# A change to a kernel

A Trainium2 kernel in raw Bass. Each change is traced through the code before it is run; then its result is given, and at the end why.

## The inputs

From the reference program:

~~~python
kernel_name = 'mk_gnn_resnorm_d4_gnn_r32_e7ddc2'
~~~

The reference program's inputs, by name, type and shape:

~~~text
x: float32 [3125, 96]
src: int32 [50000]
dst: int32 [50000]
edge_attr_32: float32 [50000, 32]
edge_weight: float32 [50000]
L1_gnn_W0: float32 [2, 96, 96]
L1_gnn_b0: float32 [2, 96]
L1_gnn_W1: float32 [2, 96, 96]
L1_gnn_b1: float32 [2, 96]
L1_gnn_W2: float32 [2, 192, 96]
L1_gnn_b2: float32 [2, 96]
L3_gnn_W1_msg: float32 [96, 96]
L3_gnn_W1_edge: float32 [32, 96]
L3_gnn_W1_root: float32 [96, 96]
L3_gnn_b1: float32 [96]
L3_gnn_W2_msg: float32 [96, 96]
L3_gnn_W2_edge: float32 [32, 96]
L3_gnn_W2_root: float32 [96, 96]
L3_gnn_b2: float32 [96]
~~~

## The kernel

This version passes the check below. Parts that the changes do not touch are left out, as marked.

~~~python
from contextlib import ExitStack, contextmanager
import concourse.bass as bass
from concourse import mybir
F32 = mybir.dt.float32
F16 = mybir.dt.float16
BF16 = mybir.dt.bfloat16
I32 = mybir.dt.int32
ALU = mybir.AluOpType
ACT = mybir.ActivationFunctionType
AX = mybir.AxisListType
RMAX = bass.bass_isa.ReduceOp.max
P = 128
# ... lines 13 to 19 stand in the diff
MORE = -(-T // 8) * 8
SLOTS = NW + MORE
SG = -(-SLOTS // P)
FG = NW // P
KEYS = NB * W
SPLIT = (0, 131, 261, T)
PARTS = len(SPLIT) - 1
MB = NB + PARTS
STEPS, ALPHA = 16, 0.1
GROUP = 4
# ... lines 30 to 42 stand in the diff
ECN = 2 * STEPS
# ... lines 44 to 51 stand in the diff
def stage(nc, tag):
    used = []
    def sem(name):
        used.append(nc.alloc_semaphore(f"{name}_{tag}"))
        return used[-1]
    with ExitStack() as c:
        yield c, sem
    nc.clear_and_free_semaphores(used)
    nc.all_engine_barrier()
class Names:
# ... lines 62 to 64 left out
        self.eng, self.sem, self.n = eng, sem, 0
# ... lines 66 to 69 left out
def carver(at):
    flat, at_byte = at.rearrange("p i n -> p (i n)"), [0]
    def take(name, shape, dtype):
        count = 1
        for n in shape[1:]:
            count *= n
        size = 2 if dtype == F16 else 4
        start = at_byte[0] // 2
        at_byte[0] += -(-count * size // 64) * 64
        assert at_byte[0] <= 2 * flat.shape[1]
        part = flat[0:shape[0], start:start + count * size // 2]
        part = part if dtype == F16 else part.bitcast(dtype)
        return part.rearrange("p (a b) -> p a b", b=shape[2]) if len(shape) == 3 else part
    return take
def bc_mid(ap, n):
    return ap.unsqueeze(1).to_broadcast([ap.shape[0], n, ap.shape[1]])
def blocks_of(ap):
    return ap.rearrange("p (i f) -> p i f", f=D)
# ... lines 88 to 123 left out
def prepare(nc, m, d):
    with stage(nc, "prepare") as (c, sem):
        sb = carver(m.at[:])
        dsti, srci = sb("dsti", [P, T], I32), sb("srci", [P, T], I32)
# ... lines 128 to 147 left out
        spread, srcs, headr = sem("places_spread"), sem("sources_loaded"), sem("heads_read")
        ahead, unset = sem("streams_before_loaded"), sem("first_stream_set")
# ... lines 150 to 162 left out
        slots, rows, offs = sem("slot_rows"), sem("slot_edges"), sem("offsets_stored")
# ... lines 164 to 166 left out
        def _(sp):
            sp.dma_start(dsti[:], d.dst_s).then_inc(edges, 16)
            sp.dma_start(srci[:], d.src_s).then_inc(srcs, 16)
            sp.dma_start(m.w[:], d.w_s).then_inc(srcs, 16)
            sp.wait_ge(unset, 1)
            sp.dma_start(prevs[1:P, 0:1], d.dst_s[0:P - 1, T - 1:T], allow_slow_non_contiguous=True).then_inc(ahead, 16)
# ... lines 173 to 177 left out
            sp.dma_start(srow[:], d.ptr.rearrange("(a n) -> a n", a=1).to_broadcast([P, 16 * NB])).then_inc(read, 16)
# ... lines 179 to 187 left out
        def _(g):
# ... lines 189 to 192 left out
            for k in range(SG):
                nc.gpsimd.indirect_dma_start(dg[:, k, :], None, d.dst_rows,
                                             bass.IndirectOffsetOnAxis(ti[:, k:k + 1], 0)).then_inc(rows, 16)
                nc.gpsimd.indirect_dma_start(sg[:, k, :], None, d.src_rows,
                                             bass.IndirectOffsetOnAxis(ti[:, k:k + 1], 0)).then_inc(rows, 16)
            g.wait_ge(rows, 32 * SG)
        @b.vector
        def _(v):
# ... lines 201 to 228 left out
            v.sem_inc(lowr, 1)
# ... lines 230 to 318 left out
        def _(a):
# ... lines 320 to 327 left out
        def _(pe):
            pe.wait_ge(consts, 1)
            nc.tensor.matmul(m.ps[:, 0, 0:NB], zero16[:], zero16[:, 0:NB], start=True, stop=False,
                             skip_group_check=True).then_inc(zeroed, 1)
            pe.wait_ge(zeroed, 1)
            pe.sem_inc(free, 2)
            for k in range(T // TURN):
                for h, (a, n) in enumerate(((0, HALF[0]), (HALF[0], HALF[1]))):
                    pe.wait_ge(lows, 2 * k + h + 1)
                    for j in range(a, a + n):
                        mm = nc.tensor.matmul(m.ps[:, 0, 0:NB], onelo[:, j, :],
# ... lines 339 to 347 left out
            for k in range(SG):
                nc.tensor.transpose(m.ps[:, 4 + k // 4, (k % 4) * P:(k % 4 + 1) * P], rel[:, k, :], m.ident[:])
                mm = nc.tensor.transpose(m.ps[:, 6 + k // 4, (k % 4) * P:(k % 4 + 1) * P], lof[:, k, :], m.ident[:])
            mm.then_inc(turned, 1)
def build_counts(nc, m, d):
    with stage(nc, "build") as (c, sem):
        sb = lambda n, s, t: c.enter_context(nc.sbuf_tensor(n, s, t))
# ... lines 355 to 361 left out
        onehot, product = sem("onehots"), sem("slot_products")
        copied, added = sem("pairs_copied"), sem("slots_added")
# ... lines 364 to 390 left out
            def onehots(s):
                if s >= RING:
                    v.wait_ge(product, s - RING + 1)
                nc.vector.tensor_scalar(onekey[:, s % RING, :], m.row16[:, 0:KEYS], m.keyT[:, s:s + 1], None,
                                        ALU.is_equal)
                nc.vector.tensor_scalar(oneplace[:, s % RING, :], m.row16[:, 0:P], m.lowT[:, s:s + 1], None,
                                        ALU.is_equal).then_inc(onehot, 1)
# ... lines 398 to 422 left out
def count_product(nc, m, parts, blk, bank, before=None):
# ... lines 424 to 426 left out
        mm = nc.tensor.matmul(m.ps[:, bank, 0:2 * D], m.at[:, s, blk * P:(blk + 1) * P], parts[:, s, :],
                              start=(s == 0), stop=(s == NB - 1))
# ... lines 429 to 431 left out
        sb = lambda n, s, t: c.enter_context(nc.sbuf_tensor(n, s, t))
        parts = sb("parts", [P, 2, NB, 2 * D], F16)
# ... lines 434 to 439 left out
        un, scl = sb("un0", [P, 1], F32), sb("scl0", [P, 1], F32)
        chain, mx, amx, ready = sem("l0_chain"), sem("g_max"), sem("g_max_all"), sem("g_parts")
        prod, taken, high = sem("l0_products"), sem("l0_product_taken"), sem("high_part")
# ... lines 443 to 543 left out
def sage(nc, m, d, layer):
    with stage(nc, f"l1_{layer}") as (c, sem):
        sb = lambda n, s, t: c.enter_context(nc.sbuf_tensor(n + f"_{layer}", s, t))
# ... lines 547 to 551 left out
        parts = sb("nbparts", [P, NB, 2 * D], F16)
# ... lines 553 to 556 left out
        un, scl = sb("un1", [P, 1], F32), sb("scl1", [P, 1], F32)
        wl, chain = sem("sage_weights"), sem("sage_chain")
        turned, xcp, nbd, hsd = sem("x_turned"), sem("xT_copied"), sem("nb_product"), sem("hs_product")
        nbc, hsc, outd, outc = sem("nb_copied"), sem("hs_copied"), sem("self_out"), sem("self_out_taken")
        mx, amx, ready = sem("nb_max"), sem("nb_max_all"), sem("nb_parts")
        prod, aggc, aggt, aggtc = sem("agg_product"), sem("agg_copied"), sem("agg_turned"), sem("aggT_copied")
        outb, outbc, half = sem("agg_out"), sem("agg_out_taken"), sem("agg_half")
# ... lines 564 to 576 left out
        def _(g):
# ... lines 578 to 580 left out
        def _(a):
            for g in range(NG + 1):
# ... lines 583 to 588 left out
                if g >= 1:
# ... lines 590 to 595 left out
                    nc.scalar.activation(hsT[:, q % 2, 0:n], m.ps[0:D, 4 + q % 2, 0:n], ACT.Identity,
                                         bias=b1[:]).then_inc(hsc, 1)
# ... lines 598 to 606 left out
        def _(v):
# ... lines 608 to 660 left out
        def _(pe):
            for g in range(NG + 2):
# ... lines 663 to 669 left out
                if 1 <= g <= NG:
# ... lines 671 to 679 left out
                    for j in range(n):
                        mm = nc.tensor.matmul(m.ps[:, 2 + q % 2, j * D:(j + 1) * D], xT[:, q % 2, j * P:(j + 1) * P],
                                              w0[:], start=True, stop=True)
                    mm.then_inc(nbd, 1)
                if g >= 2:
# ... lines 685 to 688 left out
                    for j in range(n):
                        mm = nc.tensor.matmul(m.ps[:, 6 + q % 2, j * D:(j + 1) * D], hsT[:, q % 2, j * P:(j + 1) * P],
# ... lines 691 to 693 left out
            for i in range(NB + 2):
                if i < NB:
                    if i >= 4:
                        pe.wait_ge(aggc, i - 3)
                    count_product(nc, m, parts, i, i % 4).then_inc(prod, 1)
                if 1 <= i <= NB:
# ... lines 700 to 703 left out
                    nc.tensor.transpose(m.ps[0:D, 4 + q % 2, 0:P], agg[:, q % 2, :], m.ident[:]).then_inc(aggt, 1)
# ... lines 705 to 711 left out
def weighted_sum(nc, m, d):
    with stage(nc, "l2") as (c, sem):
        sb = lambda n, s, t: c.enter_context(nc.sbuf_tensor(n, s, t))
        R, CW = 6, 512
# ... lines 716 to 726 left out
        eld, wl = sem("edges_loaded3"), sem("conv_weights")
        srcti, srctf = sb("srcti", [P, T], I32), sb("srctf", [P, T], F32)
        srct = sb("srct", [P, T], F16)
# ... lines 730 to 733 left out
        used, farg = sem("weights_used"), sem("carried_x_gathered")
        whole, wided, wided_v = sem("sums_done"), sem("sums_copied"), sem("sums_copied_v")
# ... lines 736 to 738 left out
        def _(sp):
            rows = d.mt.rearrange("(k p a) -> p k a", p=P, a=NP)
            sp.dma_start(d.xt.rearrange("(i p) f -> p i f", p=P), m.x[:]).then_inc(xst, 16)
            for k in range(MB):
                if k >= R:
                    sp.wait_ge(used, k - R + 1)
                sp.dma_start(mt[:, k % R, :], rows[:, k, :]).then_inc(fetched[k % R], 16)
# ... lines 746 to 748 left out
                if k == R + 1:
                    sp.wait_ge(stm, 1)
                    sp.dma_start(d.srct.rearrange("(p c) -> p c", p=P), srct[:]).then_inc(sts, 16)
# ... lines 752 to 754 left out
        def _(g):
            g.wait_ge(xst, 16)
            for q in range(PARTS):
                nc.gpsimd.indirect_dma_start(far[:, q, :], None, d.xt,
                                             bass.IndirectOffsetOnAxis(m.carried[:, q:q + 1], 0)).then_inc(farg, 16)
            g.wait_ge(farg, 16 * PARTS)
        @b.vector
        def _(v):
# ... lines 763 to 793 left out
            nc.vector.tensor_scalar(srct[:], srctf[:], -float(MID), None, ALU.add).then_inc(stm, 1)
# ... lines 795 to 799 left out
            v.wait_ge(whole, 1)
# ... lines 801 to 810 left out
        def _(a):
            a.dma_start(m.srci[:], d.src_s).then_inc(wl, 16)
            for k in range(2):
                a.dma_start(m.wmr[:, k, 0:D], d.Wmsg[k]).then_inc(wl, 16)
                a.dma_start(m.wmr[:, k, D:2 * D], d.Wroot[k]).then_inc(wl, 16)
                for l in range(LIMBS):
                    a.dma_start(m.we[l * DE:(l + 1) * DE, k, :], d.Wedge[k]).then_inc(wl, 16)
                a.dma_start(m.bias[:, k, :], d.bias[k].rearrange("(a f) -> a f", a=1).to_broadcast([P, D])).then_inc(wl, 16)
            a.wait_ge(whole, 1)
            for q, n in CUTS[0::2]:
                nc.scalar.activation(wide[:, q:q + n], m.ps[0:D, q // CW, 0:n], ACT.Copy).then_inc(wided, 1)
            a.wait_ge(wl, 144 + 32 * (LIMBS - 1))
            square_root(nc, a, m, 6, m.st2[:])
        @b.tensor
        def _(pe):
            for k in range(MB):
                pe.wait_ge(fetched[k % R], 16 * (k // R) + 16)
                if k == NB:
                    pe.wait_ge(farg, 16 * PARTS)
                    pe.wait_ge(rep, 1)
                    nc.tensor.matmul(m.ps[0:D, 7, 0:P], mrep[:], m.ident[:], start=True, stop=True).then_inc(rowd, 1)
                rows = m.x[:, k, :] if k < NB else far[:, k - NB, :]
                for a, n in CUTS:
                    mm = nc.tensor.matmul(m.ps[0:D, a // CW, 0:n], rows, mt[:, k % R, a:a + n], start=(k == 0),
                                          stop=(k == MB - 1))
                mm.then_inc(used, 1)
            pe.wait_ge(used, MB)
            pe.sem_inc(whole, 1)
# ... lines 839 to 848 left out
class TableSems:
    def __init__(self, sem):
        self.turned, self.xcp = sem("x_turned"), sem("xT_copied")
        self.yd, self.yc = sem("y_product"), sem("y_copied")
def table_products(nc, pe, m, q, x, w, base, ready=None):
    for g in range(NG + 1):
        if g < NG:
            a, n = GROUPS[g]
# ... lines 857 to 860 left out
            for j in range(n):
                tr = nc.tensor.transpose(m.ps[0:D, 5 + g % 2, j * P:(j + 1) * P], x[:, a + j, :], m.ident[:])
            tr.then_inc(q.turned, 1)
        if g >= 1:
            p, (a, n) = g - 1, GROUPS[g - 1]
            pe.wait_ge(q.xcp, base + p + 1)
            if p >= 2:
                pe.wait_ge(q.yc, base + p - 1)
            for j in range(n):
                mm = nc.tensor.matmul(m.ps[:, p % 2, j * D:(j + 1) * D], m.xT[:, (a + j) * P:(a + j + 1) * P], w,
                                      start=True, stop=True)
            mm.then_inc(q.yd, 1)
def table_turned(nc, a_, m, q, base):
    for g, (a, n) in enumerate(GROUPS):
        a_.wait_ge(q.turned, base + g + 1)
        nc.scalar.activation(m.xT[:, a * P:(a + n) * P], m.ps[0:D, 5 + g % 2, 0:n * P], ACT.Copy).then_inc(q.xcp, 1)
def table_copy(nc, v, m, q, base, g):
    a, n = GROUPS[g]
    v.wait_ge(q.yd, base + g + 1)
    nc.vector.tensor_reduce(m.ymax[:, g:g + 1], m.ps[:, g % 2, 0:n * D], AX.X, ALU.max, apply_absolute_value=True)
    nc.vector.tensor_copy(m.ytab[:, a:a + n, :], blocks_of(m.ps[:, g % 2, 0:n * D])).then_inc(q.yc, 1)
# ... lines 882 to 969 stand in the diff
                sp.dma_start(out.rearrange("(i p) f -> p i f", p=P), m.x[:]).then_inc(ost, 16)
                sp.wait_ge(ost, 16)
        @b.gpsimd
        def _(g):
# ... lines 974 to 988 stand in the diff
            for r in rgd:
# ... lines 990 to 1058 stand in the diff
                    table_copy(nc, v, m, q, 0, g)
                v.wait_ge(q.yc, NG)
            do(nc.vector.tensor_reduce(gm[:], m.ymax[:], AX.X, ALU.max))
# ... lines 1062 to 1131 stand in the diff
            nc.vector.tensor_tensor_scan(carT[:, 1:P], m.mrow[:, 0:P - 1], lastT[:, 0:P - 1], -BIG,
# ... lines 1133 to 1146 stand in the diff
                do(nc.vector.tensor_tensor(rg[:, blk, :], rg[:, blk, :], cg[:, blk, :], ALU.max))
                do(nc.vector.tensor_tensor(rg[:, blk, :], rg[:, blk, :], bc_last(some[:, blk], D), ALU.mult))
                do(nc.vector.tensor_tensor(rg[:, blk, :], rg[:, blk, :], root[:, blk, :], ALU.add))
                do(nc.vector.scalar_tensor_tensor(m.y[:, blk, :], rg[:, blk, :], 0.01, rg[:, blk, :], ALU.mult,
                                                  ALU.max))
                if layer == 0:
                    v.sem_inc(ydone, 1)
                    while sum(GROUPS[copied]) <= g * ENDS:
                        table_copy(nc, v, m, q, NG, copied)
                        copied += 1
                if layer == 1:
                    do(nc.vector.tensor_tensor(m.y[:, blk, :], m.y[:, blk, :], m.x[:, blk, :], ALU.add))
                    centre(nc, do, m, m.y, rg, blk)
            if layer == 0:
                for g in range(copied, NG):
                    table_copy(nc, v, m, q, NG, g)
                v.wait_ge(q.yc, 2 * NG)
            if layer == 1:
                scale_by_deviation(nc, v, do, m, m.x, m.y, 7)
                v.sem_inc(res, 1)
        @b.tensor
# ... lines 1168 to 1173 stand in the diff
                for j in range(n):
# ... lines 1175 to 1239 stand in the diff
                    i = g * ENDS + j
                    mm = nc.tensor.matmul(m.ps[:, g, j * D:(j + 1) * D], m.sel[:, i * P:(i + 1) * P], carr[:],
                                          start=True, stop=True)
                mm.then_inc(cgd, 1)
            if layer == 0:
                table_products(nc, pe, m, q, m.y, m.wmr[:, 1, 0:D], NG,
                               lambda i: pe.wait_ge(ydone, i // ENDS + 1))
def program(nc, x, src_s, dst_s, w_s, src_rows, dst_rows, eaT, src_t, W0, b0, W1, b1, W2, b2,
            Wm1, We1, Wr1, c1, Wm2, We2, Wr2, c2, out):
# ... lines 1249 to 1253 left out
    d.Wmsg, d.Wedge, d.Wroot, d.bias = [Wm1, Wm2], [We1, We2], [Wr1, Wr2], [c1, c2]
    d.ptr, d.off = dram("ptr", [16 * NB], F32), dram("off", [SG * P], I32)
    d.mt = dram("weight_matrix", [MB * P * NP], F32)
    d.xt, d.yt = dram("x_table", [NP, D], F32), dram("y_table", [NP, D], F32)
    d.eas = dram("edge_limbs", [LIMBS, DE, T, P], BF16)
    d.run, d.srct = dram("run_max", [EP, D], F32), dram("sources_by_tile", [EP], F16)
    with ExitStack() as c:
        sb = lambda n, s, t: c.enter_context(nc.sbuf_tensor(n, s, t))
        m = Names()
        m.ps = c.enter_context(nc.psum_tensor("ps", [P, 8, 512], F32))
        m.x = sb("x_sb", [P, NB, D], F32)
        m.row, m.row16, m.col = sb("row", [P, 256], F32), sb("row16", [P, 256], F16), sb("col", [P, 1], F32)
        m.ident, m.ident16 = sb("ident", [P, P], F32), sb("ident16", [P, P], F16)
        m.upper, m.neglow16 = sb("upper", [P, P], F32), sb("neglow16", [P, P], F16)
        m.ones, m.ones16 = sb("ones", [P, P], F32), sb("ones16", [P, P], F16)
# ... lines 1269 to 1274 left out
        m.before, m.carried = sb("before", [P, PARTS], F32), sb("carried", [P, PARTS], I32)
        with ExitStack() as with_at:
            m.at = with_at.enter_context(nc.sbuf_tensor("at", [P, NB, NP], F16))
# ... lines 1278 to 1290 left out
        m.srci = sb("srci_sb", [P, T], I32)
        m.brk = sb("brk", [P, T], F32)
        m.mrow = sb("mrow", [D, P], F32)
        m.endi, m.streami = sb("endi", [P, NB], I32), sb("streami", [P, NB], I32)
        m.sel = sb("stream_selector", [P, NP], F32)
        m.xT, m.ytab = sb("xT_sb", [D, NP], F32), sb("ytab", [P, NB, D], F32)
        m.wmr, m.we = sb("w_msg_root", [D, 2, 2 * D], F32), sb("w_edge", [LIMBS * DE, 2, D], F32)
        m.bias = sb("conv_bias", [P, 2, D], F32)
        m.last_stream = sb("last_stream", [P, NB], F32)
        m.nocarry, m.some = sb("nocarry", [P, NB], F32), sb("some", [P, NB], F32)
        m.shift, m.unshift = sb("shift", [P, NB], F32), sb("unshift", [P, NB], F32)
# ... lines 1302 to 1305 left out
def kernel(x, src, dst, edge_attr_32, edge_weight, L1_gnn_W0, L1_gnn_b0, L1_gnn_W1, L1_gnn_b1, L1_gnn_W2,
# ... lines 1307 to 1311 left out
    def padded(a, rows, value=0):
# ... lines 1313 to 1317 left out
    ea = padded(edge_attr_32, EP).reshape(P, T, DE)
# ... lines 1319 to 1330 left out
    for name, a in arrays.items():
        a = np.ascontiguousarray(a)
        feeds["in_" + name] = a
        args.append(nc.dram_tensor("in_" + name, a.shape, mybir.dt.from_np(a.dtype), kind="ExternalInput").ap())
    args.append(nc.dram_tensor("out", (NP, D), F32, kind="ExternalOutput").ap())
    program(nc, *args)
    got = run_bass_kernel_spmd(nc, [feeds], core_ids=[0])
    return got.results[0]["out"][:N]
~~~

## The check

Each version is built for the chip and then run in the instruction-level simulator with its race detector on. The run must end, and the outputs must be finite and agree with the reference within bounds. A version can fail by a data race, a semaphore race, a deadlock, NaN or inf, wrong values, a read of memory that it has not written, or a refusal by the build. The simulator fills memory that was never written with NaN and refuses most reads of bytes that still belong to an earlier tile.

## Change 1, to the kernel above

~~~diff
--- before.py
+++ after.py
@@ -13,7 +13,8 @@
 N, D, E, DE = 3125, 96, 50000, 32
 NB = -(-N // P)
 NP = NB * P
-T = -(-E // P)
+TURN = 28
+T = -(-E // (P * TURN)) * TURN
 EP = T * P
 W = 8
 NW = -(-N // (2 * W)) * 2
@@ -30,13 +31,16 @@
 GROUPS = [(a, min(GROUP, NB - a)) for a in range(0, NB, GROUP)]
 NG = len(GROUPS)
 ENDS = 5
-HALF = (9, 8)
-TURN = sum(HALF)
-assert T % TURN == 0
+HALF = (TURN // 2, TURN // 2)
 TN = T // TURN
-PICKED = (0, 3, 6, 9, 12)
-NPK = len(PICKED)
-PK = NPK * P
+PICKS = 8
+PBANKS = PICKS // 2
+EBANKS = 8 - PBANKS
+PK = PICKS * P
+EGROUPS = [(a, min(5, TURN - a)) for a in range(PICKS, TURN, 5)]
+NEG = len(EGROUPS)
+ESTART = {a: e for e, (a, n) in enumerate(EGROUPS)}
+STORES = ((0, EGROUPS[2][0]), (EGROUPS[2][0], TURN - EGROUPS[2][0]))
 MID = 1600
 BY_ACT = (1, 5, 8, 12, 15, 19, 22)
 LIMBS = 3
@@ -44,8 +48,6 @@
 EC = DE * EP // P // ECN
 BY_DVE = tuple(b for b in range(NB) if b not in BY_ACT)
 SPLIT_B = 13
-REST = tuple(j for j in range(TURN) if j not in PICKED)
-NR = len(REST)
 EPS = 1e-5
 BIG = 1.0e30
 @contextmanager
@@ -882,88 +884,60 @@
 def edge_conv(nc, m, d, layer, out):
     with stage(nc, f"conv_{layer}") as (c, sem):
         sb = lambda n, s, t: c.enter_context(nc.sbuf_tensor(n + f"_c{layer}", s, t))
-        root = sb("root", [P, NB, D], F32)
-        ea = sb("ea", [LIMBS * DE, TURN, P], BF16)
+        root, scaledy = sb("root", [P, NB, D], F32), sb("y_scaled", [P, NB, D], F32)
+        ea = sb("ea", [LIMBS * DE, 2, TURN, P], BF16)
         wl, wrest = sb("w_limbs", [LIMBS * DE, LIMBS, D], BF16), sb("w_rest", [LIMBS * DE, D], F32)
-        rows, pairs = sb("rows", [P, TURN, D], F32), sb("picked_pairs", [P, NPK, 2, D], F32)
-        eap = sb("ea_picked", [LIMBS * DE, NPK, P], BF16)
-        run = sb("run", [P, TURN, D], F32)
-        whole = sb("whole_messages", [P, 4, D], F32)
-        slot = [j % 3 for j in range(TURN - 1)] + [3]
+        msg, pairs = sb("messages", [P, 2, TURN, D], F32), sb("picked_pairs", [P, PICKS, 2, D], F32)
         carT, carr, lastT = sb("carT", [D, P], F32), sb("carr", [P, D], F32), sb("lastT", [D, P], F32)
-        rg, cg = sb("rg", [P, NB, D], F32), sb("cg", [P, NB, D], F32)
         parts = sb("yparts", [P, NB, 2 * D], F16)
         hot = sb("source_onehots", [P, NB, PK], F16)
-        srcb, gap = sb("sources_spread", [P, 2, NPK, P], F16), sb("source_gaps", [P, PK], F16)
+        after = carver(hot[:])
+        rg, cg, qrep = after("rg", [P, NB, D], F32), after("cg", [P, NB, D], F32), after("stream_rep", [P, NB, P], F32)
+        srcb, gap = sb("sources_spread", [P, 2, PICKS, P], F16), sb("source_gaps", [P, PK], F16)
         gm, ga, wm = sb("gmc", [P, 1], F32), sb("gac", [P, 1], F32), sb("wmax", [LIMBS * DE, 1], F32)
         un, scl = sb("unc", [P, 1], F32), sb("sclc", [P, 1], F32)
         some = sb("some_unscaled", [P, NB], F32)
         q, chain, ydone = TableSems(sem), sem("conv_chain"), sem("ends_done")
-        mx, amx, scaled = sem("y_max"), sem("y_max_all"), sem("y_scaled")
-        split, wscaled = sem("y_parts"), sem("edge_weights_scaled")
+        mx, amx, scales, scaled = sem("y_max"), sem("y_max_all"), sem("scale_known"), sem("y_scaled")
+        highs, split, wscaled = sem("y_high_parts"), sem("y_parts"), sem("edge_weights_scaled")
         yst, eal = sem("y_stored"), [sem("ea_a"), sem("ea_b")]
-        got = {j: sem(f"row_{j}_gathered") for j in range(TURN) if j not in PICKED}
+        got = [[sem(f"rows_{side}_{g}_gathered") for g in range(NEG)] for side in "ab"]
         srcl = [sem("sources_a_loaded"), sem("sources_b_loaded")]
         hotv, hota, gapd = sem("onehots_by_vector"), sem("onehots_by_scalar"), sem("gaps")
         used, closed, picked = sem("onehots_used"), sem("picked_terms_added"), sem("rows_picked")
-        eapl = sem("ea_picked_loaded")
-        runz = sem("run_cleared")
-        msg, ran, rst = sem("edge_terms"), sem("running_max"), [sem("run_a"), sem("run_b")]
-        summed = sem("messages_summed")
+        paired, seeded = sem("pairs_added"), sem("first_maximum_set")
+        terms, added, ran = sem("edge_terms"), sem("edge_terms_added"), sem("running_max")
+        rst = [[sem(f"run_{side}_{h}_stored") for h in range(2)] for side in "ab"]
         lt, sc, ct, cc = sem("last_turned"), sem("carries"), sem("carry_turned"), sem("carry_copied")
         rgd = [sem(f"ends_gathered_{g}") for g in range(NB // ENDS)]
         cgd, res, ost = sem("carries_selected"), sem("result"), sem("out_stored")
         rd, rc = sem("root_product"), sem("root_copied")
-        if layer == 0:
-            qrep = sb("stream_rep", [P, NB, P], F32)
-            spread, ends, seld = sem("streams_spread"), sem("streams_in_rows"), sem("selector_made")
+        spread, ends, seld = sem("streams_spread"), sem("streams_in_rows"), sem("selector_made")
         b = c.enter_context(nc.Block())
-        spans = ((0, HALF[0]), (HALF[0], HALF[1]))
-        EB = 3
+        by_vector, by_scalar = len(BY_DVE), len(BY_ACT)
         @b.sync
         def _(sp):
             rdram = d.run.rearrange("(p t) f -> p t f", t=T)
             limbs = d.eas.rearrange("l q t e -> (l q) t e")
-            def load_picked_ea(k):
-                of = limbs[:, bass.ds(k * TURN, 3 * NPK), :].rearrange("q (i s) e -> q i s e", s=3)[:, :, 0, :]
-                sp.dma_start(eap[:], of).then_inc(eapl, 16)
-            def load_ea(k, h):
-                a, n = spans[h]
-                sp.dma_start(ea[:, a:a + n, :], limbs[:, bass.ds(k * TURN + a, n), :]).then_inc(eal[h], 16)
+            def load_ea(k):
+                sp.dma_start(ea[:, k % 2, :, :], limbs[:, k * TURN:(k + 1) * TURN, :]).then_inc(eal[k % 2], 16)
             def store_run(k, h):
-                a, n = spans[h]
-                sp.dma_start(rdram[:, bass.ds(k * TURN + a, n), :], run[:, a:a + n, :]).then_inc(rst[h], 16)
-            load_picked_ea(0)
-            for h in range(2):
-                load_ea(0, h)
-            sp.wait_ge(runz, 1)
-            for h in range(2):
-                store_run(0, h)
+                a, n = STORES[h]
+                sp.dma_start(rdram[:, k * TURN + a:k * TURN + a + n, :], msg[:, k % 2, a:a + n, :]).then_inc(rst[k % 2][h], 16)
+            load_ea(0)
+            load_ea(1)
             sp.wait_ge(scaled, 1)
-            sp.dma_start(d.yt.rearrange("(i p) f -> p i f", p=P), m.ytab[:]).then_inc(yst, 16)
-            sp.wait_ge(closed, NPK)
-            load_picked_ea(1)
-            def turn(k, more, ahead):
-                if more:
-                    sp.wait_ge(msg, NR * k + NR // 2)
-                    load_ea(k + 1, 0)
-                sp.wait_ge(ran, TURN * k + (TURN + spans[1][0]))
+            sp.dma_start(d.yt.rearrange("(i p) f -> p i f", p=P), scaledy[:]).then_inc(yst, 16)
+            for k in range(TN):
+                sp.wait_ge(ran, TURN * k + STORES[1][0])
                 store_run(k, 0)
-                if more:
-                    sp.wait_ge(msg, NR * k + NR)
-                    load_ea(k + 1, 1)
-                if ahead:
-                    sp.wait_ge(closed, NPK * k + 2 * NPK)
-                    load_picked_ea(k + 2)
-                sp.wait_ge(ran, TURN * k + 2 * TURN)
+                if k + 2 < TN:
+                    sp.wait_ge(terms, NEG * k + NEG)
+                    load_ea(k + 2)
+                sp.wait_ge(ran, TURN * k + TURN)
                 store_run(k, 1)
-            with sp.Fori(0, TN // 2 - 1) as k:
-                turn(2 * k, True, True)
-                turn(2 * k + 1, True, True)
-            for k in range(TN - 3, TN):
-                turn(k, k < TN - 1, k < TN - 2)
-            for r in rst:
-                sp.wait_ge(r, 16 * TN + 16)
+            for r in rst[0] + rst[1]:
+                sp.wait_ge(r, 16 * (TN // 2))
             sp.wait_ge(yst, 16)
             if layer == 1:
                 sp.wait_ge(res, 1)
@@ -974,15 +948,20 @@
             g.wait_ge(mx, 1)
             nc.gpsimd.partition_all_reduce(ga[:], gm[:], P, RMAX).then_inc(amx, 1)
             g.wait_ge(yst, 16)
-            for t in range(T):
-                if t % TURN in PICKED:
-                    continue
-                if t >= TURN:
-                    g.wait_ge(summed, TURN + t - TURN + 1)
-                nc.gpsimd.indirect_dma_start(rows[:, t % TURN, :], None, d.yt,
-                                             bass.IndirectOffsetOnAxis(m.srci[:, t:t + 1], 0)).then_inc(got[t % TURN], 16)
-            for r in rst:
-                g.wait_ge(r, 16 * TN + 16)
+            for k in range(TN):
+                for e, (a, n) in enumerate(EGROUPS):
+                    for j in range(a, a + n):
+                        if k >= 2 and j == PICKS:
+                            g.wait_ge(rst[k % 2][0], 16 * (k // 2))
+                        if k >= 2 and j == STORES[1][0]:
+                            g.wait_ge(rst[k % 2][1], 16 * (k // 2))
+                        if k >= 1 and j == TURN - 1:
+                            g.wait_ge(ran, TURN * (k - 1) + 1)
+                        nc.gpsimd.indirect_dma_start(msg[:, k % 2, j, :], None, d.yt,
+                                                     bass.IndirectOffsetOnAxis(m.srci[:, k * TURN + j:k * TURN + j + 1],
+                                                                               0)).then_inc(got[k % 2][e], 16)
+            for r in rst[0] + rst[1]:
+                g.wait_ge(r, 16 * (TN // 2))
             for i in range(NB):
                 nc.gpsimd.indirect_dma_start(rg[:, i, :], None, d.run,
                                              bass.IndirectOffsetOnAxis(m.endi[:, i:i + 1], 0)).then_inc(rgd[i // ENDS], 16)
@@ -990,69 +969,65 @@
                 g.wait_ge(r, 16 * ENDS)
         @b.scalar
         def _(a_):
+            sources = d.srct.rearrange("(t e) -> t e", e=P)
+            def load_sources(k):
+                of = sources[k * TURN:k * TURN + PICKS, :]
+                a_.dma_start(srcb[:, k % 2, :, :], of.unsqueeze(0).to_broadcast([P, PICKS, P])).then_inc(srcl[k % 2], 16)
+            def onehots(k, blocks):
+                for b in blocks:
+                    n = BY_ACT.index(b)
+                    a_.wait_ge(srcl[k % 2], 16 * (k // 2) + 16)
+                    if k >= 1:
+                        a_.wait_ge(used, NB * (k - 1) + b + 1)
+                    nc.scalar.activation(gap[:], srcb[:, k % 2, :, :].rearrange("p i e -> p (i e)"), ACT.Abs,
+                                         bias=m.unshift[:, b:b + 1]).then_inc(gapd, 1)
+                    a_.wait_ge(gapd, by_scalar * k + n + 1)
+                    nc.scalar.activation(hot[:, b, :], gap[:], ACT.Relu, bias=1.0, scale=-1.0).then_inc(hota, 1)
+                    a_.wait_ge(hota, by_scalar * k + n + 1)
+            def take_rows(k):
+                for i in range(PBANKS):
+                    a_.wait_ge(closed, PBANKS * k + i + 1)
+                    if k >= 1:
+                        a_.wait_ge(paired, PBANKS * (k - 1) + i + 1)
+                    nc.scalar.activation(pairs[:, 2 * i:2 * i + 2, :, :].rearrange("p i a f -> p (i a f)"),
+                                         m.ps[:, i, 0:4 * D], ACT.Copy).then_inc(picked, 1)
+            low = [b for b in BY_ACT if b < SPLIT_B]
+            high = [b for b in BY_ACT if b >= SPLIT_B]
+            load_sources(0)
+            load_sources(1)
             if layer == 0:
                 table_turned(nc, a_, m, q, 0)
+            onehots(0, BY_ACT)
+            a_.wait_ge(scales, 1)
+            nc.scalar.activation(parts[:, :, 0:D], m.ytab[:], ACT.Copy, scale=scl[:]).then_inc(highs, 1)
+            a_.wait_ge(hotv, by_vector)
+            load_sources(2)
+            onehots(1, low)
+            take_rows(0)
+            for k in range(TN):
+                if k + 1 < TN:
+                    onehots(k + 1, high)
+                if k + 2 < TN:
+                    if k + 3 < TN:
+                        a_.wait_ge(hotv, by_vector * (k + 2))
+                        load_sources(k + 3)
+                    onehots(k + 2, low)
+                if k + 1 < TN:
+                    take_rows(k + 1)
+            if layer == 0:
                 nc.scalar.activation(qrep[:], bc_last(m.last_stream[:], P), ACT.Copy).then_inc(spread, 1)
-            sources = d.srct.rearrange("(t e) -> t e", e=P)
-            def load_sources(k, side):
-                of = sources[bass.ds(k * TURN, 3 * NPK), :].rearrange("(i s) e -> i s e", s=3)[:, 0, :]
-                a_.dma_start(srcb[:, side, :, :], of.unsqueeze(0).to_broadcast([P, NPK, P])).then_inc(srcl[side], 16)
-            def onehots(k, side, half, blocks):
-                for b in blocks:
-                    n = BY_ACT.index(b)
-                    a_.wait_ge(srcl[side], 16 * half + 16)
-                    if not (isinstance(k, int) and k == 0):
-                        a_.wait_ge(used, NB * k + (b + 1 - NB))
-                    nc.scalar.activation(gap[:], srcb[:, side, :, :].rearrange("p i e -> p (i e)"), ACT.Abs,
-                                         bias=m.unshift[:, b:b + 1]).then_inc(gapd, 1)
-                    a_.wait_ge(gapd, len(BY_ACT) * k + (n + 1))
-                    nc.scalar.activation(hot[:, b, :], gap[:], ACT.Relu, bias=1.0, scale=-1.0).then_inc(hota, 1)
-                    a_.wait_ge(hota, len(BY_ACT) * k + (n + 1))
-            def take_rows(k):
-                for i, j in enumerate(PICKED):
-                    a_.wait_ge(closed, NPK * k + (i + 1))
-                    if not (isinstance(k, int) and k == 0):
-                        a_.wait_ge(summed, TURN * k + (j + 1))
-                    nc.scalar.activation(pairs[:, i, :, :].rearrange("p a f -> p (a f)"), m.ps[:, i, 0:2 * D],
-                                         ACT.Copy).then_inc(picked, 1)
-            low = [b for b in BY_ACT if b < SPLIT_B]
-            high = [b for b in BY_ACT if b >= SPLIT_B]
-            def turn(k, half, odd, more, ahead):
-                if more:
-                    onehots(k + 1, 1 - odd, half + odd, high)
-                if ahead:
-                    a_.wait_ge(hotv, len(BY_DVE) * k + 2 * len(BY_DVE))
-                    if k_of_next(k):
-                        load_sources(k + 3, 1 - odd)
-                    onehots(k + 2, odd, half + 1, low)
-                if more:
-                    take_rows(k + 1)
-            k_of_next = lambda k: not isinstance(k, int) or k + 3 < TN
-            load_sources(0, 0)
-            load_sources(1, 1)
-            onehots(0, 0, 0, BY_ACT)
-            a_.wait_ge(hotv, len(BY_DVE))
-            load_sources(2, 0)
-            onehots(1, 1, 0, low)
-            take_rows(0)
-            with a_.Fori(0, TN // 2 - 1) as k:
-                turn(2 * k, k, 0, True, True)
-                turn(2 * k + 1, k, 1, True, True)
-            for k in range(TN - 3, TN):
-                turn(k, k // 2, k % 2, k < TN - 1, k < TN - 2)
-            if layer == 0:
                 table_turned(nc, a_, m, q, NG)
             if layer == 1:
                 square_root(nc, a_, m, 7, m.st2[:])
         @b.vector
         def _(v):
             do = Chain(v, chain)
-            def onehots(k, side, half, blocks):
+            def onehots(k, blocks):
                 for b in blocks:
-                    v.wait_ge(srcl[side], 16 * half + 16)
-                    if not (isinstance(k, int) and k == 0):
-                        v.wait_ge(used, NB * k + (b + 1 - NB))
-                    nc.vector.tensor_scalar(hot[:, b, :], srcb[:, side, :, :].rearrange("p i e -> p (i e)"),
+                    v.wait_ge(srcl[k % 2], 16 * (k // 2) + 16)
+                    if k >= 1:
+                        v.wait_ge(used, NB * (k - 1) + b + 1)
+                    nc.vector.tensor_scalar(hot[:, b, :], srcb[:, k % 2, :, :].rearrange("p i e -> p (i e)"),
                                             m.shift[:, b:b + 1], None, ALU.is_equal).then_inc(hotv, 1)
             if layer == 0:
                 for g in range(NG):
@@ -1062,70 +1037,59 @@
             do(nc.vector.tensor_reduce(wm[:], m.we[:, layer, :], AX.X, ALU.max, apply_absolute_value=True))
             do(nc.vector.tensor_scalar(wm[:], wm[:], 2.0 ** -20, None, ALU.mult))
             nc.vector.tensor_tensor(gm[0:LIMBS * DE, :], gm[0:LIMBS * DE, :], wm[:], ALU.max).then_inc(mx, 1)
-            nc.vector.memset(run[:], -BIG).then_inc(runz, 1)
-            onehots(0, 0, 0, BY_DVE)
-            for g, (a, n) in enumerate(GROUPS):
-                v.wait_ge(rd, g + 1)
-                nc.vector.tensor_tensor(root[:, a:a + n, :], blocks_of(m.ps[:, 2 + g % 2, 0:n * D]),
-                                        bc_mid(m.bias[:, layer, :], n), ALU.add).then_inc(rc, 1)
+            nc.vector.memset(msg[:, 1, TURN - 1, :], -BIG).then_inc(seeded, 1)
+            onehots(0, BY_DVE[:by_vector // 2])
             v.wait_ge(amx, 1)
             scale_of(nc, do, m, ga[:], scl[:], un[:])
-            nc.vector.tensor_scalar(m.ytab[:], m.ytab[:], scl[:], None, ALU.mult).then_inc(scaled, 1)
+            v.sem_inc(scales, 1)
+            nc.vector.tensor_scalar(scaledy[:], m.ytab[:], scl[:], None, ALU.mult).then_inc(scaled, 1)
             v.wait_ge(scaled, 1)
-            do(nc.vector.tensor_copy(parts[:, :, 0:D], m.ytab[:]))
-            nc.vector.tensor_tensor(parts[:, :, D:2 * D], m.ytab[:], parts[:, :, 0:D], ALU.subtract).then_inc(split, 1)
-            do(nc.vector.tensor_scalar(some[:], m.some[:], un[:], None, ALU.mult))
+            v.wait_ge(highs, 1)
+            nc.vector.tensor_tensor(parts[:, :, D:2 * D], scaledy[:], parts[:, :, 0:D], ALU.subtract).then_inc(split, 1)
+            onehots(0, BY_DVE[by_vector // 2:])
             do(nc.vector.tensor_scalar(wrest[:], m.we[:, layer, :], scl[0:LIMBS * DE, :], None, ALU.mult))
             for l in range(LIMBS - 1):
                 do(nc.vector.tensor_copy(wl[:, l, :], wrest[:]))
                 do(nc.vector.tensor_tensor(wrest[:], wrest[:], wl[:, l, :], ALU.subtract))
             nc.vector.tensor_copy(wl[:, LIMBS - 1, :], wrest[:]).then_inc(wscaled, 1)
-            if layer == 0:
-                for g, (a, n) in enumerate(GROUPS):
-                    v.wait_ge(ends, g + 1)
-                    nc.vector.tensor_scalar(m.sel[:, a * P:(a + n) * P], m.ps[:, 4 + g % 4, 0:n * P], m.col[:], None,
-                                            ALU.is_equal).then_inc(seld, 1)
+            do(nc.vector.tensor_scalar(some[:], m.some[:], un[:], None, ALU.mult))
             low = [b for b in BY_DVE if b < SPLIT_B]
             high = [b for b in BY_DVE if b >= SPLIT_B]
-            onehots(1, 1, 0, low)
-            v.wait_ge(runz, 1)
-            v.sem_inc(ran, TURN)
-            v.sem_inc(summed, TURN)
-            def turn(k, half, odd, more, ahead):
-                for j in range(TURN + 1):
-                    if j < TURN:
-                        if j in PICKED:
-                            i = PICKED.index(j)
-                            v.wait_ge(picked, NPK * k + (i + 1))
-                            nc.vector.tensor_tensor(whole[:, slot[j], :], pairs[:, i, 0, :], pairs[:, i, 1, :],
-                                                    ALU.add).then_inc(summed, 1)
-                        else:
-                            u = REST.index(j)
-                            v.wait_ge(msg, NR * k + (u + 1))
-                            v.wait_ge(got[j], 16 * k + 16)
-                            nc.vector.tensor_tensor(whole[:, slot[j], :], rows[:, j, :], m.ps[:, 5 + u % EB, 0:D],
-                                                    ALU.add).then_inc(summed, 1)
-                    if more and 1 <= j <= 8:
-                        onehots(k + 1, 1 - odd, half + odd,
-                                high[(j - 1) * len(high) // 8:j * len(high) // 8])
-                    if ahead and 9 <= j:
-                        onehots(k + 2, odd, half + 1, low[(j - 9) * len(low) // 9:(j - 8) * len(low) // 9])
-                    if j >= 1:
-                        e = j - 1
-                        for h, (a, n) in enumerate(spans):
-                            if e == a:
-                                v.wait_ge(rst[h], 16 * k + 16)
-                        v.wait_ge(summed, TURN * k + (e + 1 + TURN))
-                        v.wait_ge(ran, TURN * k + (e + TURN))
-                        nc.vector.scalar_tensor_tensor(run[:, e, :], run[:, (e - 1) % TURN, :],
-                                                       m.brk[:, bass.ds(k * TURN + e, 1)],
-                                                       whole[:, slot[e], :], ALU.add, ALU.max).then_inc(ran, 1)
-            with v.Fori(0, TN // 2 - 1) as k:
-                turn(2 * k, k, 0, True, True)
-                turn(2 * k + 1, k, 1, True, True)
-            for k in range(TN - 3, TN):
-                turn(k, k // 2, k % 2, k < TN - 1, k < TN - 2)
-            v.wait_ge(ran, T + TURN)
+            onehots(1, low)
+            v.wait_ge(seeded, 1)
+            def add_pairs(k, i):
+                v.wait_ge(picked, PBANKS * k + i + 1)
+                nc.vector.tensor_tensor(msg[:, k % 2, 2 * i:2 * i + 2, :], pairs[:, 2 * i:2 * i + 2, 0, :],
+                                        pairs[:, 2 * i:2 * i + 2, 1, :], ALU.add).then_inc(paired, 1)
+            def add_terms(k, e):
+                a, n = EGROUPS[e]
+                v.wait_ge(terms, NEG * k + e + 1)
+                v.wait_ge(got[k % 2][e], 16 * n * (k // 2 + 1))
+                nc.vector.tensor_tensor(msg[:, k % 2, a:a + n, :], msg[:, k % 2, a:a + n, :],
+                                        blocks_of(m.ps[:, PBANKS + (NEG * k + e) % EBANKS, 0:n * D]),
+                                        ALU.add).then_inc(added, 1)
+            for k in range(TN):
+                made = [(k + 1, b) for b in high if k + 1 < TN], [(k + 2, b) for b in low if k + 2 < TN]
+                made = [x for part in made for x in part]
+                if k >= 2:
+                    v.wait_ge(rst[k % 2][0], 16 * (k // 2))
+                for j in range(TURN):
+                    if j < PICKS:
+                        if j % 2 == 0:
+                            add_pairs(k, j // 2)
+                            v.wait_ge(paired, PBANKS * k + j // 2 + 1)
+                    elif j in ESTART:
+                        add_terms(k, ESTART[j])
+                        v.wait_ge(added, NEG * k + ESTART[j] + 1)
+                    if TURN * k + j >= 1:
+                        v.wait_ge(ran, TURN * k + j)
+                    prev = msg[:, k % 2, j - 1, :] if j else msg[:, 1 - k % 2, TURN - 1, :]
+                    nc.vector.scalar_tensor_tensor(msg[:, k % 2, j, :], prev, m.brk[:, TURN * k + j:TURN * k + j + 1],
+                                                   msg[:, k % 2, j, :], ALU.add, ALU.max).then_inc(ran, 1)
+                    for n, x in enumerate(made):
+                        if n * TURN // len(made) == j:
+                            onehots(x[0], [x[1]])
+            v.wait_ge(ran, T)
             v.wait_ge(lt, 1)
             do(nc.vector.tensor_copy(lastT[:], m.ps[0:D, 6, 0:P]))
             do(nc.vector.memset(carT[:, 0:1], -BIG))
@@ -1133,14 +1097,22 @@
                                          ALU.add, ALU.max).then_inc(sc, 1)
             v.wait_ge(ct, 1)
             nc.vector.tensor_copy(carr[:], m.ps[:, 7, 0:D]).then_inc(cc, 1)
+            for g, (a, n) in enumerate(GROUPS):
+                v.wait_ge(rd, g + 1)
+                nc.vector.tensor_tensor(root[:, a:a + n, :], blocks_of(m.ps[:, 2 + g % 2, 0:n * D]),
+                                        bc_mid(m.bias[:, layer, :], n), ALU.add).then_inc(rc, 1)
+            if layer == 0:
+                for g, (a, n) in enumerate(GROUPS):
+                    v.wait_ge(ends, g + 1)
+                    nc.vector.tensor_scalar(m.sel[:, a * P:(a + n) * P], m.ps[:, 4 + g % 2, 0:n * P], m.col[:], None,
+                                            ALU.is_equal).then_inc(seld, 1)
             for g in range(NB // ENDS):
                 blk = slice(g * ENDS, (g + 1) * ENDS)
                 v.wait_ge(cgd, g + 1)
                 do(nc.vector.tensor_tensor(cg[:, blk, :], blocks_of(m.ps[:, g, 0:ENDS * D]),
                                            bc_last(m.nocarry[:, blk], D), ALU.add))
+            v.wait_ge(rc, NG)
             copied = 0
-            if layer == 0:
-                v.wait_ge(yst, 16)
             for g in range(NB // ENDS):
                 blk = slice(g * ENDS, (g + 1) * ENDS)
                 v.wait_ge(rgd[g], 16 * ENDS)
@@ -1168,6 +1140,57 @@
         def _(pe):
             if layer == 0:
                 table_products(nc, pe, m, q, m.x, m.wmr[:, 0, 0:D], 0)
+                pe.wait_ge(q.yc, NG)
+            def pick(k, b):
+                if b in BY_ACT:
+                    pe.wait_ge(hota, by_scalar * k + BY_ACT.index(b) + 1)
+                else:
+                    pe.wait_ge(hotv, by_vector * k + BY_DVE.index(b) + 1)
+                for i in range(PICKS):
+                    if b == 0 and k >= 1 and i % 2 == 0:
+                        pe.wait_ge(picked, PBANKS * (k - 1) + i // 2 + 1)
+                    at = 2 * D * (i % 2)
+                    mm = nc.tensor.matmul(m.ps[:, i // 2, at:at + 2 * D], hot[:, b, i * P:(i + 1) * P], parts[:, b, :],
+                                          start=(b == 0 and i % 2 == 0), stop=False, skip_group_check=True)
+                mm.then_inc(used, 1)
+            def close(k):
+                pe.wait_ge(eal[k % 2], 16 * (k // 2) + 16)
+                for i in range(PICKS):
+                    at = 2 * D * (i % 2)
+                    for l in range(LIMBS):
+                        mm = nc.tensor.matmul(m.ps[:, i // 2, at:at + D], ea[:, k % 2, i, :], wl[:, l, :], start=False,
+                                              stop=(l == LIMBS - 1 and i % 2 == 1), skip_group_check=True)
+                    if i % 2:
+                        mm.then_inc(closed, 1)
+            def edge_terms(k, e):
+                a, n = EGROUPS[e]
+                pe.wait_ge(eal[k % 2], 16 * (k // 2) + 16)
+                if NEG * k + e >= EBANKS:
+                    pe.wait_ge(added, NEG * k + e - EBANKS + 1)
+                for j in range(n):
+                    for l in range(LIMBS):
+                        mm = nc.tensor.matmul(m.ps[:, PBANKS + (NEG * k + e) % EBANKS, j * D:(j + 1) * D],
+                                              ea[:, k % 2, a + j, :], wl[:, l, :], start=(j == 0 and l == 0),
+                                              stop=(j == n - 1 and l == LIMBS - 1), skip_group_check=True)
+                mm.then_inc(terms, 1)
+            pe.wait_ge(split, 1)
+            for b in range(NB):
+                pick(0, b)
+            pe.wait_ge(wscaled, 1)
+            close(0)
+            for k in range(TN):
+                done = 0
+                for e in range(NEG):
+                    edge_terms(k, e)
+                    if k + 1 < TN:
+                        upto = -(-(e + 1) * NB // NEG)
+                        for b in range(done, upto):
+                            pick(k + 1, b)
+                        done = upto
+                if k + 1 < TN:
+                    close(k + 1)
+            pe.wait_ge(ran, T)
+            nc.tensor.transpose(m.ps[0:D, 6, 0:P], msg[:, (TN - 1) % 2, TURN - 1, :], m.ident[:]).then_inc(lt, 1)
             for g, (a, n) in enumerate(GROUPS):
                 if g >= 2:
                     pe.wait_ge(rc, g - 1)
@@ -1175,65 +1198,20 @@
                     mm = nc.tensor.matmul(m.ps[:, 2 + g % 2, j * D:(j + 1) * D], m.xT[:, (a + j) * P:(a + j + 1) * P],
                                           m.wmr[:, layer, D:2 * D], start=True, stop=True)
                 mm.then_inc(rd, 1)
+                if g == 1:
+                    pe.wait_ge(sc, 1)
+                    nc.tensor.transpose(m.ps[:, 7, 0:D], carT[:], m.ident[0:D, 0:D]).then_inc(ct, 1)
             if layer == 0:
-                pe.wait_ge(q.yc, NG)
                 pe.wait_ge(spread, 1)
                 for g, (a, n) in enumerate(GROUPS):
-                    if g >= 4:
-                        pe.wait_ge(seld, g - 3)
+                    if g >= 2:
+                        pe.wait_ge(seld, g - 1)
                     for j in range(n):
-                        mm = nc.tensor.matmul(m.ps[:, 4 + g % 4, j * P:(j + 1) * P], qrep[:, a + j, :], m.ident[:],
+                        mm = nc.tensor.matmul(m.ps[:, 4 + g % 2, j * P:(j + 1) * P], qrep[:, a + j, :], m.ident[:],
                                               start=True, stop=True)
                     mm.then_inc(ends, 1)
                 pe.wait_ge(seld, NG)
             pe.wait_ge(rc, NG)
-            pe.wait_ge(split, 1)
-            pe.wait_ge(wscaled, 1)
-            def pick(k, b):
-                if b in BY_ACT:
-                    pe.wait_ge(hota, len(BY_ACT) * k + (BY_ACT.index(b) + 1))
-                else:
-                    pe.wait_ge(hotv, len(BY_DVE) * k + (BY_DVE.index(b) + 1))
-                for i in range(NPK):
-                    if b == 0 and not (isinstance(k, int) and k == 0):
-                        pe.wait_ge(picked, NPK * k + (i + 1 - NPK))
-                    one = hot[:, b, i * P:(i + 1) * P]
-                    mm = nc.tensor.matmul(m.ps[:, i, 0:2 * D], one, parts[:, b, :], start=(b == 0), stop=False)
-                mm.then_inc(used, 1)
-                if b == NB - 1:
-                    pe.wait_ge(eapl, 16 * k + 16)
-                    for i in range(NPK):
-                        for l in range(LIMBS):
-                            mm = nc.tensor.matmul(m.ps[:, i, 0:D], eap[:, i, :], wl[:, l, :], start=False,
-                                                  stop=(l == LIMBS - 1))
-                        mm.then_inc(closed, 1)
-            for b in range(NB):
-                pick(0, b)
-            def turn(k, more):
-                done = 0
-                for u, j in enumerate(REST):
-                    for h, (a, n) in enumerate(spans):
-                        if u == h * NR // 2:
-                            pe.wait_ge(eal[h], 16 * k + 16)
-                    pe.wait_ge(summed, TURN * k + (TURN + REST[u - EB] + 1 if u >= EB else REST[u - EB] + 1))
-                    for l in range(LIMBS):
-                        mm = nc.tensor.matmul(m.ps[:, 5 + u % EB, 0:D], ea[:, j, :], wl[:, l, :], start=(l == 0),
-                                              stop=(l == LIMBS - 1))
-                    mm.then_inc(msg, 1)
-                    if more:
-                        upto = min(NB, -(-(u + 1) * NB // NR))
-                        for b in range(done, upto):
-                            pick(k + 1, b)
-                        done = upto
-            with pe.Fori(0, TN // 2 - 1) as k:
-                turn(2 * k, True)
-                turn(2 * k + 1, True)
-            for k in range(TN - 3, TN):
-                turn(k, k < TN - 1)
-            pe.wait_ge(ran, T + TURN)
-            nc.tensor.transpose(m.ps[0:D, 6, 0:P], run[:, TURN - 1, :], m.ident[:]).then_inc(lt, 1)
-            pe.wait_ge(sc, 1)
-            nc.tensor.transpose(m.ps[:, 7, 0:D], carT[:], m.ident[0:D, 0:D]).then_inc(ct, 1)
             pe.wait_ge(cc, 1)
             for g in range(NB // ENDS):
                 for j in range(ENDS):
~~~

### Trace

1. The diff, in order.
- Constants: TURN 28; T = ceil(50000/3584)*28 = 392; TN = 14; PICKS 8, banks 0-3 for picks, 4-7 for edge terms. EGROUPS = (8,5),(13,5),(18,5),(23,5), so NEG = 4. STORES = (0,18),(18,10).
- Buffers: `msg` [P,2,28,D] replaces rows, run and whole; `scaledy` is new; `ea` is two-deep; `rg`, `cg`, `qrep` are carved from `hot`.
- sync: unrolled loads of `ea`, stores of `msg` on `rst[k%2][h]`.
- gpsimd: gathers straight into `msg[:, k % 2, j, :]`, with waits on `rst` and `ran`.
- scalar: `srcb` loads, one-hots, high parts (`highs`), `take_rows`, late `qrep`.
- vector: `add_pairs`, `add_terms`, in-place scan; root and selector moved to the tail.
- tensor: packed picks, grouped edge terms, tail moved.

2. Constants elsewhere. EC = 32*392/32 = 392. HALF = (14,14), and prepare's loop runs 14 turns. MORE was ceil(391/8)*8 = 392 and stays 392, so SG is unchanged. The onelo declarations are left out, and nothing is inferred from them.

3. Space. `hot` 51200, `ea` 14336, `msg` 21504, `pairs` 6144, root and scaledy 19200, `parts` 9600, srcb and gap 6144, small ones about 2400: near 130.5 KB. Printed persistent tensors add about 60 KB. The estimate is near 195 KB, though hidden lines prevent an exact total. The carver takes 9600+9600+12800 = 32000 of the 51200 bytes of `hot`.

4. Does the overlay collide with live one-hots? The `rg` gathers wait for all `rst` at 112. The last store waits `ran` 392, which needs `paired`, `picked`, `closed`, and so every pick(13, b). `qrep` follows take_rows(13), which waits on the same `closed`. `cg` comes after `ran` T on vector. All three are behind the last read of `hot`.

5. PSUM groups. In pick, `start=(b == 0 and i % 2 == 0)` clears a bank's bits; the odd i then finds clear bits at columns 192:384 and overwrites. The Trainium skill's PSUM page allows exactly this: `first_mm` on the first matmul of the bank, disjoint columns for the rest. Edge terms do it with j=0, l=0 and 480 columns. Bank reuse: edge_terms(1,0) waits `added` 1; pick(1,0) at i=0 waits `picked` 1. Both cover the previous reader.

6. Can the engines block each other? First trip: PE does edge_terms(0,0), then picks (1,0..6), e=1 (1,7..12), e=2 (1,13..18), e=3 (1,19..24). The low one-hots for k=1 exist before the loops. Vector makes the nine high ones by j = 8*28//18 = 12, needing only `terms` 1. ACT waits `hotv` 36, then makes (2, low), which needs picks (1, b<13), then take_rows(1). Middle trip k=1: `added` 1 exists, picks (2,0) need `picked` 5..8 from take_rows(1), which needs `paired` 1..4, from trip 0. At k=12, made has 9 blocks, block 18 at j=12, before add_terms(12,3) at j=23. close(3) needs load_ea(3), which needs `ran` 46 and `terms` 8, and neither depends on close(3). No cycle appears.

7. `highs`: ACT writes parts from m.ytab with `scale=scl[:]`, after `scales`. Vector subtracts after `highs` and `scaled`. Layer 0's removed `yst` wait guarded ytab against the store; the store now reads `scaledy`, so ytab's last readers are the ACT copy and the vector scale, both finished long before the tail's table_copy. The per-partition scale operand is a legal ACT input.

8. `srcb` and `ea` reuse. load_sources(k+3) follows `hotv` 18*(k+2) and ACT's own one-hots of k+1, so that side is drained. load_ea(k+2) follows `terms` 4k+4; close(k) precedes those matmuls on PE, and matmuls complete in order.

9. `msg` as gather target. For k≥2 and j=8 gpsimd waits `rst[k % 2][0]` at 16*(k//2); at j=18 it waits `rst[k % 2][1]`; at j=27 it waits `ran` 28(k-1)+1. Slot 27 is read by the next turn's first scan, and that last wait covers it (k=1: the seed in side 1 is read by ran 1, and the gather waits for 1).

10. Is every slot's last reader behind the store it waits for? The scan reads `prev = msg[:, k % 2, j - 1, :]`. So slot 17 is read by the scan of j=18, the first step after the first store's range. In numbers: store_run(0,0) waits `ran` 18, which slots 0..17 having been written satisfies. The scan (0,18) that reads slot 17 raises `ran` to 19. The gather (2,17) writes msg[:,0,17,:] and waits, through j=8, only for `rst[0][0]` ≥ 16, which is store_run(0,0).

11. Does any other wait put the scan (0,18) before that gather? The earlier gpsimd waits are `yst`; k=1, j=27: `ran` ≥ 1; k=2, j=8: `rst[0][0]` ≥ 16. The `rst[0][1]` wait, which would imply `ran` 28, stands at j=18, one gather later. sync issues store_run(0,0) after `ran` 18 only; its `terms` 4 wait and `ran` 28 wait come after that DMA. No chain reaches `ran` 19.

12. Is it merely formal? At j=18 vector first runs `add_terms(k, ESTART[j])`, which waits `terms` 3 and `got[0][2]` 80, and only then the scan. The store can finish meanwhile. Gathers of turn 0 issued earlier do not order this either. The gather could replace slot 17 before the running maximum is read. The same gap recurs for every k from 0 to 11, in both layers.

13. The other end: slots 18..27 wait for the second store, after `ran` 28(k+1), which covers their in-turn readers; slots 0..7 are rewritten by vector itself, after `rst[k%2][0]` and after its own scans. Only slot 17 is exposed.

14. Tail. Root uses banks 2-3 with `rc`, the selector 4-5 with `seld`, carries 0-4 after `rc` NG, `seld` NG and `cc`. m.xT is overwritten by layer 0's second table only after PE's later transposes. These are ordered.

15. Weighing: space, groups and progress hold as far as printed. The fault is the unordered read of msg slot 17 by the scan (k,18) against the gather (k+2,17). It depends on no unseen line, and a detector that follows semaphore order should report it at k=0 of the first layer. In time the scan usually wins, so values alone might survive. The forecast is a data race.

Verdict before the run: it fails with a data race (chance of passing: 15 in 100).

### Result

The version failed with a data race.

~~~text
RaceCondition: Single-core race (core 0)
WRITE(messages_c0) without proper synchronization with prior op READ(messages_c0) which is DVE instruction #4262, but this WRITE is only synchronized with DVE instructions through #4259. The current op is SDMA packets on SWDGE queue 0 (qPoolDynamic) engines 0,1,2,3,4,5,6,7,8,9,10,11,12,13,14,15 (#458 on engine 0).
Prior Instruction I-19173 : DVE TensorScalarPtr wait:S[running_max_conv_0]>=18 out=[dt.float32@messages_c0_set+1728:[[5376, 128], [1, 96]]] in=[dt.float32@messages_c0_set+1632:[[5376, 128], [1, 96]], dt.float32@brk_set+18:[[392, 128], [1, 1]], dt.float32@messages_c0_set+1728:[[5376, 128], [1, 96]]] op0=AluOpType.add reverse0=False op1=AluOpType.max reverse1=False apply_transpose=False is_tensor_scalar_addr=False is_scalar_tensor_tensor=True is_tensor_tensor_scan=False negate_second_output=False  update:S[running_max_conv_0]++1
Current Instruction I-17330 :  PL DMACopy out=[dt.float32@messages_c0_set+1632:[[5376, 128], [1, 96]]] in=[dt.float32@y_table_set:[[96, 3200], [1, 96]], dt.int32@srci_sb_set+73:[[392, 128], [1, 1]], R[Pool_last_index_17328]] queue=qPoolDynamic mode=Copy oob_is_err=True cce_op=AluOpType.bypass single_packet=False ant_dge_precooked=False  update:S[rows_a_1_gathered_conv_0]+=16
~~~

## Trying a fix

Step 10 found this. Current write: offset 1632 = 17*96, index 73 = 2*28+17, gather (2,17). Prior read: DVE #4262, scan (0,18), which waited for `running_max` 18 and raises it to 19. The store's wait must count that scan; no other slot is exposed.

~~~diff
--- before.py
+++ after.py
@@ -930,5 +930,5 @@
             sp.dma_start(d.yt.rearrange("(i p) f -> p i f", p=P), scaledy[:]).then_inc(yst, 16)
             for k in range(TN):
-                sp.wait_ge(ran, TURN * k + STORES[1][0])
+                sp.wait_ge(ran, TURN * k + STORES[1][0] + 1)
                 store_run(k, 0)
                 if k + 2 < TN:
~~~

Each first-half store now follows scan (k,18), so `rst[k % 2][0]` also orders that read of slot 17 before gather (k+2,17). Scan (k,18) needs only `terms` 4k+3 and gathers of turn k, which wait on stores of turn k-2, so no cycle arises. No space is added. The main risk is a fault later in the run that this race hid, in the moved tail or the carved buffers. Chance of passing: 79 in 100.

The patched version passed the check.

In the simulator the check found no race, deadlock or bad value; the patched version was not run on a chip. The patch cures the fault and gives up the first store's overlap with scan (k,18). Moving the `rst[k % 2][1]` wait up to j = 17 should also do, untried. "needs only `terms` 4k+3 and gathers of turn k" is false: the scan also needs `picked`, `added` and earlier `ran` counts.

## Why change 1 failed

A gather that refills a slot must be ordered after the slot's last reader; having the stored value written is not enough. The rule comes from the code and the message. Before the change the gathers filled `rows`, behind a wait on `summed`, and `run` was rewritten by vector itself, after its own scans. A chip has no ordering here either, so late vector work could read gathered rows as the running maximum.

The trace in hindsight. The forecast was right; steps 10 and 11 decided it. Step 11's list of earlier gpsimd waits leaves out `g.wait_ge(mx, 1)`, and its "after `ran` 18 only" leaves out sync's `scaled` wait; vector raises both before its first scan, so the conclusion stands. Step 6's "needing only `terms` 1" is false: before j = 12 vector also waits for `picked` 1 to 4, `got[0][0]`, its own `paired`, `added` and `ran` counts, and the `srcl` and `used` counts of the one-hots; the patched version's pass shows no deadlock there.

Step 3 is loose: "The estimate is near 195 KB" does not follow from its own 130.5 and 60, which give 190.5. The printed persistent tensors come to about 56 KB, so nearer 187. It also rests on left-out allocations, as it says. The result settles that the build accepted the space, and the pass of the patched version clears the overlay, bank and deadlock doubts in the simulator. The recurrence for k from 0 to 11 follows from the code; the message shows only k=0.

To carry over. When an in-place scan replaces separate buffers and a store's completion frees slots for refilling, check that the store's wait, or another wait before the refill, also covers the next step's read of the last stored slot, not only its write. Slot 27 is safe in the second way, by the gather's own wait on `ran`. Test the boundary slot of each store range.
